# A change to a kernel

A Trainium2 kernel in raw Bass. Each change is traced through the code before it is run; then its result is given, and at the end why.

## The inputs

From the reference program:

~~~python
kernel_name = 'mk_macaron_d1_jaxref_r8_c54fbb'
_drawn_inputs = setup_inputs
def setup_inputs(seed: int=0):
    np.random.seed(seed)
    _w = jnp.asarray
    def _L0_attn_setup():
        import jax, jax.numpy as jnp
        import numpy as np
        key = jax.random.key(seed)
        ks = jax.random.split(key, 5)
        B, T, D = (4, 512, 128)
        x = jax.random.normal(ks[0], (B, T, D), dtype=jnp.float32)
        Wqkv = jax.random.normal(ks[1], (D, 3 * D), dtype=jnp.float32) * D ** (-0.5)
        bqkv = jax.random.normal(ks[2], (3 * D,), dtype=jnp.float32) * 0.02
        Wout = jax.random.normal(ks[3], (D, D), dtype=jnp.float32) * D ** (-0.5)
        bout = jax.random.normal(ks[4], (D,), dtype=jnp.float32) * 0.02
        return {'x': x, 'Wqkv': Wqkv, 'bqkv': bqkv, 'Wout': Wout, 'bout': bout}
    _L0_attn_in = _L0_attn_setup()
    def _L0_ffn_setup():
        import jax, jax.numpy as jnp
        import numpy as np
        N_EMBD = 128
        NUM_EXPERTS = 8
        TOP_K = 2
        D_FF = 4 * N_EMBD
        B, S = (4, 256)
        key = jax.random.key(seed)
        ks = jax.random.split(key, 7)
        scale = lambda fan_in: 1.0 / np.sqrt(fan_in)
        x = jax.random.normal(ks[0], (B, S, N_EMBD), dtype=jnp.float32)
        W_router = jax.random.normal(ks[1], (N_EMBD, NUM_EXPERTS), dtype=jnp.float32) * scale(N_EMBD)
        b_router = jnp.zeros((NUM_EXPERTS,), dtype=jnp.float32)
        W1 = jax.random.normal(ks[2], (NUM_EXPERTS, N_EMBD, D_FF), dtype=jnp.float32) * scale(N_EMBD)
        b1 = jnp.zeros((NUM_EXPERTS, D_FF), dtype=jnp.float32)
        W2 = jax.random.normal(ks[3], (NUM_EXPERTS, D_FF, N_EMBD), dtype=jnp.float32) * scale(D_FF)
        b2 = jnpp = jnp.zeros((NUM_EXPERTS, N_EMBD), dtype=jnp.float32)
        return {'x': x, 'W_router': W_router, 'b_router': b_router, 'W1': W1, 'b1': b1, 'W2': W2, 'b2': b2}
    _L0_ffn_in = _L0_ffn_setup()
    _d = {'L0_attn_x': _L0_attn_in['x'], 'L0_attn_Wqkv': _L0_attn_in['Wqkv'], 'L0_attn_bqkv': _L0_attn_in['bqkv'], 'L0_attn_Wout': _L0_attn_in['Wout'], 'L0_attn_bout': _L0_attn_in['bout'], 'L0_ffn_W_router': _L0_ffn_in['W_router'], 'L0_ffn_b_router': _L0_ffn_in['b_router'], 'L0_ffn_W1': _L0_ffn_in['W1'], 'L0_ffn_b1': _L0_ffn_in['b1'], 'L0_ffn_W2': _L0_ffn_in['W2'], 'L0_ffn_b2': _L0_ffn_in['b2']}
    _x0 = _d['L0_attn_x']
    _d['L0_attn_x'] = jax.random.normal(jax.random.fold_in(jax.random.key(seed), 1), (4, 512, 128), dtype=_x0.dtype)
    del _x0
    return _d
def setup_inputs(seed=0):
    import zlib
    import numpy as np
    out = dict(_drawn_inputs(seed))
    spreads = {'L0_ffn_b_router': (0.0, 0.1), 'L0_ffn_b1': (0.0, 0.1), 'L0_ffn_b2': (0.0, 0.1)}
    factors = {'L0_attn_bqkv': 2.812}
    for name, (base, spread) in spreads.items():
        noise = np.random.default_rng([zlib.crc32(name.encode()), seed]).standard_normal(out[name].shape)
        drawn = base * np.exp(spread * noise) if base else spread * noise
        out[name] = jnp.asarray(drawn.astype(out[name].dtype))
    for name, factor in factors.items():
        out[name] = (out[name] * factor).astype(out[name].dtype)
    return out
~~~

## The kernel

This version passes the check below. Parts that the changes do not touch are left out, as marked.

~~~python
from contextlib import ExitStack
import concourse.bass as bass
from concourse import mybir
P = 128
F32 = mybir.dt.float32
F16 = mybir.dt.float16
I32 = mybir.dt.int32
ALU = mybir.AluOpType
ACT = mybir.ActivationFunctionType
AX_X = mybir.AxisListType.X
# ... lines 11 to 18 stand in the diff
    E, _, FF = w1.shape
    CH = FF // P
    TB = SEQ // P
    NT = BATCH * TB
# ... lines 23 to 28 stand in the diff
    first = [sum(tiles[:u]) for u in range(U + 1)]
    MAXT = max(tiles)
    KMAX = max(len(bs) for _, bs in UNITS) * TB
# ... lines 32 to 40 stand in the diff
    GAP = 18
# ... lines 42 to 49 left out
        pick[u] = route1[UNITS[u][1][-1]] + ROUTE_LEN
# ... lines 51 to 64 left out
    down_at = {begin[u] + 2 * j + 2 * AHEAD + 1: (u, j) for u in range(U) for j in range(tiles[u])}
    def due(n, starts, k):
        return [i for i, t in starts.items() if n - t == k]
    x_v = x.rearrange("b (p j) d -> b p j d", j=TB)
    out_v = out.rearrange("b (p j) d -> b p j d", j=TB)
    ROOMS = 2
    room_tiles = [max(tiles[u] for u in range(U) if u % ROOMS == r) for r in range(ROOMS)]
    x_rows = [nc.dram_tensor(f"x_rows{r}", (room_tiles[r] * P, 2 * D), F16, kind="Internal").ap() for r in range(ROOMS)]
    y_rows = [nc.dram_tensor(f"y_rows{u}", (tiles[u] * P, D), F32, kind="Internal").ap() for u in range(U)]
    with ExitStack() as ctx:
        def sb(name, shape, dt=F32):
            return ctx.enter_context(nc.sbuf_tensor(name, shape, dt))
        def sem(name):
            return ctx.enter_context(nc.semaphore(name))
        bank = [ctx.enter_context(nc.psum_tensor(f"bank{i}", [P, 512], F32)) for i in range(8)]
        up_ps = bank[0:3]
        down_ps = bank[3]
# ... lines 82 to 89 stand in the diff
        ones_e = sb("ones_e", [P, E, E])
# ... lines 91 to 93 left out
        steps = sb("steps", [P, KMAX])
# ... lines 95 to 119 stand in the diff
        xnT = sb("xnT", [P, 2, GROUP])
        lg = sb("lg", [P, NT, E])
        t0 = sb("t0", [P, NT, E])
# ... lines 123 to 135 left out
        eid_f = sb("eid_f", [P, MAXT])
        slot_i = sb("slot_i", [P, LAYERS, 2, NT], I32)
        eid = sb("eid", [P, U, MAXT], I32)
        dlt = sb("dlt", [P, LAYERS, NT])
        ex = sb("ex", [P, LAYERS, NT])
        den = sb("den", [P, NT])
        wgt = sb("wgt", [P, LAYERS, 2, NT])
        xT = [sb(f"xT{i}", [P, 2, MAXT * P], F16) for i in range(3)]
        h_s = sb("h_s", [P, 3, 2, FF], F16)
# ... lines 145 to 151 stand in the diff
        wout_b = sb("wout_b", [P, 2, D])
        kv_sum = sb("kv_sum", [P, BATCH])
        a_mv = sb("a_mv", [P, NT, 2])
        a_stats = sb("a_stats", [P, NT, 6])
# ... lines 156 to 162 stand in the diff
        w2_room = w2_raw[:, :, :, :].rearrange("p e c d -> p (e c d)")
        a_xn = w1_room[:, 0:2 * GROUP].rearrange("p (b t d) -> p b t d", b=2, t=TB)
        a_xT = w1_room[:, 2 * GROUP:4 * GROUP].rearrange("p (b n) -> p b n", b=2)
        q32 = w1_room[:, 4 * GROUP:6 * GROUP].rearrange("p (b n) -> p b n", b=2)
        q_sq = w1_room[:, 6 * GROUP:8 * GROUP].rearrange("p (b n) -> p b n", b=2)
# ... lines 168 to 187 stand in the diff
        w2_lo = sem("w2_lo")
        b2_hi = sem("b2_hi")
        b2_ok = sem("b2_ok")
# ... lines 191 to 199 left out
        r_lgc = sem("r_lgc")
# ... lines 201 to 205 left out
        r_eid = sem("r_eid")
# ... lines 207 to 211 left out
        e_hi = sem("e_hi")
        e_lo = sem("e_lo")
        e_down = sem("e_down")
        e_y = sem("e_y")
        y_st = [sem(f"y_st{u}") for u in range(U)]
# ... lines 217 to 227 left out
        a_q = sem("a_q")
# ... lines 229 to 250 left out
        def stores(u):
            return (tiles[u] + 1) // 2
        block = ctx.enter_context(nc.Block())
        @block.sync
# ... lines 255 to 282 stand in the diff
                    sp.wait_ge(e_up, first[u - 2])
                for c, (k, m) in enumerate(chunks(u)):
                    sp.dma_start_transpose(xT[u % 3][:, :, k * P:m * P], x_rows[u % ROOMS][k * P:m * P, :]).then_inc(x_ld[u % 3][c], 16)
            def store_rows(u, k, m):
                sp.wait_ge(e_y, first[u] + m)
                sp.dma_start(y_rows[u][k * P:m * P, :].rearrange("(j p) d -> p j d", p=P), y_sb[u % 2][:, k:m, :]).then_inc(y_st[u], 16)
            def store_out(b):
                sp.wait_ge(c_done, order(1, b) + 1)
                sp.dma_start(out_v[b], res[:, b * TB:(b + 1) * TB, :]).then_inc(out_st, 16)
# ... lines 292 to 300 left out
            sp.wait_ge(out_st, 16 * BATCH)
# ... lines 302 to 319 stand in the diff
                            pattern=[[1, E], [-1, E]], channel_multiplier=0).then_inc(consts, 1)
            g.iota(iota_tile[:, :], [[1, MAXT]], base=0, channel_multiplier=0,
                   allow_small_or_imprecise_dtypes=True).then_inc(consts, 1)
            g.iota(prio[:, :], [[-1, E]], base=E, channel_multiplier=0,
# ... lines 324 to 335 stand in the diff
                pool.wait_ge(r_slot, u + 1)
                if u < ROOMS:
                    pool.wait_ge(x_blank[u], 16)
                else:
                    for c in range(len(chunks(u - ROOMS))):
                        pool.wait_ge(x_ld[(u - ROOMS) % 3][c], 16 * ((u - ROOMS) // 3 + 1))
                for t in range(bs[0] * TB, (bs[-1] + 1) * TB):
                    for c in range(2):
                        g.indirect_dma_start(x_rows[u % ROOMS], bass.IndirectOffsetOnAxis(ap=slot_i[:, l, c, t:t + 1], axis=0),
                                             x_s[:, t, :, :].rearrange("p h d -> p (h d)"), None,
                                             bounds_check=tiles[u] * P - 1, oob_is_err=False).then_inc(s_done[u], 16)
            def gather(u):
                l, bs = UNITS[u]
                pool.wait_ge(y_st[u], 16 * stores(u))
                for b in bs:
# ... lines 351 to 388 stand in the diff
            def route_norm(l, b, t):
                i = order(l, b)
                if t == 0:
                    act.wait_ge(r_s, i + 1)
                    if i >= 2:
# ... lines 394 to 400 stand in the diff
            def route_hi(l, b):
# ... lines 402 to 405 left out
                s.activation(x_s[:, b * TB:(b + 1) * TB, 0, :], xn[:, i % 2, :, :], ACT.Copy).then_inc(r_hi, 1)
            def route_xT(l, b):
# ... lines 408 to 411 left out
                s.activation(xnT[:, i % 2, :], ps_d[:, :], ACT.Copy).then_inc(r_xT, 1)
            def shares(l):
                act.wait_ge(r_dlt, sum(units_in[:l + 1]))
                s.activation(ex[:, l, :], dlt[:, l, :], ACT.Exp).then_inc(r_ex, 1)
            def hidden(u, j):
                q = first[u] + j
                act.wait_ge(e_up, q + 1)
# ... lines 419 to 433 stand in the diff
            def att_norm(b, t):
                if t == 0:
# ... lines 436 to 446 stand in the diff
            def att_xT(b):
                act.wait_ge(a_T, b + 1)
                if b >= 2:
                    act.wait_ge(a_q, b - 1)
                s.activation(a_xT[:, b % 2, :], ps_a[:, :], ACT.Copy).then_inc(a_xTc, 1)
            def att_v(b, h):
# ... lines 453 to 455 left out
                s.activation(v_sb[:, b % 2, 2 * h:2 * h + 2, :],
                             (ps_b, ps_c)[h][:, :].rearrange("p (t n) -> p t n", t=2)[:, :, D:2 * D], ACT.Copy).then_inc(a_v, 1)
# ... lines 458 to 465 left out
            def att_rk(b):
                act.wait_ge(a_kk, 2 * b + 2)
                s.activation(a_root[:, 1, b * TB:(b + 1) * TB], a_sq[:, 1, b * TB:(b + 1) * TB], ACT.Sqrt).then_inc(a_rk, 1)
            def att_q(b):
                act.wait_ge(a_q, b + 1)
                if b >= 2:
                    act.wait_ge(a_y, b - 1)
                s.activation(q32[:, b % 2, :], ps_a[:, :], ACT.Copy).then_inc(a_qe, 1)
            def att_qq(b):
                s.activation(q_sq[:, b % 2, :], ps_a[:, :], ACT.Square).then_inc(a_qe, 1)
# ... lines 476 to 482 stand in the diff
                        route_root(l, b)
# ... lines 484 to 487 left out
                    for b in due(n, starts, 7):
# ... lines 489 to 501 stand in the diff
                    att_norm(b, 0)
# ... lines 503 to 523 left out
                if n == share1:
# ... lines 525 to 532 stand in the diff
            count = [0]
            def link(ins):
# ... lines 535 to 552 stand in the diff
                i = order(l, b)
                for t in range(TB):
                    r = v.bn_stats(stats[:, i * TB + t, :], res[:, b * TB + t, :])
                link(r)
            def route_var(l, b):
# ... lines 558 to 560 left out
                link(r)
                v.tensor_scalar(sq[:, cols(l, b)], mv[:, cols(l, b), 1], EPS, None, ALU.add).then_inc(r_var, 1)
# ... lines 563 to 571 stand in the diff
                tt = slice(b * TB, (b + 1) * TB)
                dve.wait_ge(r_hi, i + 1)
# ... lines 574 to 580 stand in the diff
                N = len(bs) * TB
                pri = prio[:, :].unsqueeze(1).to_broadcast((P, N, E))
                if c == 0:
                    dve.wait_ge(r_lgc, order(l, bs[-1]) + 1)
# ... lines 585 to 620 left out
            def place_experts(u):
                n = tiles[u]
# ... lines 623 to 641 stand in the diff
                    dve.wait_ge(c_got[b], 16 * 2 * TB * (l + 1))
# ... lines 643 to 663 left out
            def att_var(b):
# ... lines 665 to 667 left out
                link(r)
                v.tensor_scalar(a_sq[:, 0, c], a_mv[:, c, 1], EPS, None, ALU.add).then_inc(a_var, 1)
# ... lines 670 to 679 stand in the diff
                    dve.wait_ge(wo_in, 32)
                v.tensor_tensor(res_b[:, b % 2, :, :], res[:, b * TB:(b + 1) * TB, :],
                                b_o[:, :].unsqueeze(1).to_broadcast((P, TB, D)), ALU.add).then_inc(a_rb, 1)
            def att_kxv(b, h):
# ... lines 684 to 686 left out
                v.tensor_tensor(kxv[:, b % 2, 2 * h:2 * h + 2, :],
                                (ps_b, ps_c)[h][:, :].rearrange("p (t n) -> p t n", t=2)[:, :, 0:D],
                                v_sb[:, b % 2, 2 * h:2 * h + 2, :], ALU.mult).then_inc(a_kxv, 1)
# ... lines 690 to 692 left out
            def att_weight(b):
# ... lines 694 to 698 left out
                v.tensor_scalar(wout_b[:, b % 2, :], wout[:, :], kv_sum[:, b:b + 1], None, ALU.mult).then_inc(a_w, 1)
            def att_out(b, h):
# ... lines 701 to 704 left out
                for t in (2 * h, 2 * h + 1):
                    k = b * TB + t
                    r = v.scalar_tensor_tensor(out=res[:, k, :], in0=ps_c[:, t * D:(t + 1) * D], scalar=a_rstd[:, 2, k:k + 1],
                                               in1=res_b[:, b % 2, t, :], op0=ALU.mult, op1=ALU.add)
# ... lines 709 to 716 stand in the diff
                        route_stats(l, b)
# ... lines 718 to 737 left out
                if n == share0 + 1:
# ... lines 739 to 749 stand in the diff
                            combine_first(l, b, k)
# ... lines 751 to 770 left out
                for b in due(n, att, 26):
# ... lines 772 to 798 stand in the diff
                pe.wait_ge(r_xn, i + 1)
# ... lines 800 to 806 stand in the diff
                    r = nc.tensor.transpose(ps_d[:, t * P:(t + 1) * P], xn[:, i % 2, t, :], ident[:, :])
# ... lines 808 to 816 stand in the diff
                pe.wait_ge(r_mask, u + 1)
# ... lines 818 to 820 left out
                for k in range(1, N + 1):
                    r = mm(o[:, k * E:(N + 1) * E], ones16[:, :], m[:, 0:(N + 1 - k) * E], start=False, stop=(k == N), skip_group_check=True)
                r.then_inc(r_pre, 1)
# ... lines 824 to 875 stand in the diff
            def att_kv(b, h):
                if h == 0:
                    pe.wait_ge(a_xTc, b + 1)
# ... lines 879 to 891 stand in the diff
                for t in range(TB):
                    mm(ps_b[:, t:t + 1], q_sq[:, b % 2, t * P:(t + 1) * P], ones[:, :], start=True, stop=True)
# ... lines 894 to 897 left out
            def att_project(b):
                pe.wait_ge(a_w, b + 1)
# ... lines 900 to 906 stand in the diff
                    for b in due(n, starts, 7):
                        route_turn(l, b)
                    for b in due(n, starts, 9):
# ... lines 910 to 919 stand in the diff
# ... lines 920 to 952 left out
~~~

## The check

Each version is built for the chip and then run in the instruction-level simulator with its race detector on. The run must end, and the outputs must be finite and agree with the reference within bounds. A version can fail by a data race, a semaphore race, a deadlock, NaN or inf, wrong values, a read of memory that it has not written, or a refusal by the build. The simulator fills memory that was never written with NaN and refuses most reads of bytes that still belong to an earlier tile.

## Change 1, to the kernel above

~~~diff
--- before.py
+++ after.py
@@ -11,8 +11,8 @@
 EPS = 1e-5
 W1_SCALE = 16.0
 W2_SCALE = 64.0
+HALVED = 0.5 / (W1_SCALE * W2_SCALE)
 FAR = -3.0e38
-OFFSET = 0.5
 UNITS = [(0, (0,)), (0, (1, 2)), (0, (3,)), (1, (0,)), (1, (1,)), (1, (2,)), (1, (3,))]
 def macaron(nc, x, w_qkv, b_qkv, w_out, b_out, w_router, b_router, w1, b1, w2, b2, out):
     BATCH, SEQ, D = x.shape
@@ -23,6 +23,7 @@
     LAYERS = 2
     GROUP = TB * D
     AHEAD = 2
+    HALF = E // 2
     assert D == P
     U = len(UNITS)
     tiles = [E + (2 * SEQ * len(bs) - E) // P for _, bs in UNITS]
@@ -32,9 +33,9 @@
     unit_of = {(l, b): u for u, (l, bs) in enumerate(UNITS) for b in bs}
     units_in = [sum(l == k for l, _ in UNITS) for k in range(LAYERS)]
     ROUTE_LEN, PICK_LEN, ATT_LEN = 11, 7, 27
-    route0 = {0: 0, 1: 11, 2: 15, 3: 26}
-    pick = {0: 11, 1: 26, 2: 37}
-    weight_at = {e: 14 + 2 * e for e in range(E)}
+    route0 = {0: 0, 1: 12, 2: 18, 3: 27}
+    pick = {0: 11, 1: 29, 2: 39}
+    weight_at = {(g, c): 19 + 8 * g + c for g in range(2) for c in range(CH)}
     begin = {0: 34}
     for u in range(1, U):
         begin[u] = begin[u - 1] + 2 * tiles[u - 1]
@@ -82,8 +83,6 @@
         ps_a, ps_b, ps_c, ps_d = bank[4:8]
         res = sb("res", [P, NT, D])
         ident = sb("ident", [P, P])
-        centre = sb("centre", [P, P])
-        lift = sb("lift", [1, P])
         before16 = sb("before16", [P, P], F16)
         ones16 = sb("ones16", [P, P], F16)
         ones = sb("ones", [P, 1])
@@ -95,25 +94,24 @@
         pick2 = sb("pick2", [P, P], F16)
         w1_raw = sb("w1_raw", [P, E, FF])
         w2_raw = sb("w2_raw", [P, E, CH, D])
-        w1_s = sb("w1_s", [P, E, 2, FF], F16)
-        w2_s = sb("w2_s", [P, E, CH, 2, D], F16)
+        w1_s = [[sb(f"w1_s{h}{c}", [P, E * P], F16) for c in range(CH)] for h in range(2)]
+        w2_s = [sb(f"w2_s{c}", [P, E * 2 * D], F16) for c in range(CH)]
         wr = sb("wr", [P, E])
-        wr_c = sb("wr_c", [P, E])
+        wr_top = sb("wr_top", [P, E])
+        b_r = sb("b_r", [P, E])
         wqkv = sb("wqkv", [P, 3 * D])
-        wqkv_c = sb("wqkv_c", [P, 3 * D])
+        wqkv_top = sb("wqkv_top", [P, 3 * D])
         wout = sb("wout", [P, D])
-        br_row = sb("br_row", [1, E])
-        bqkv_row = sb("bqkv_row", [1, 3 * D])
         b_o = sb("b_o", [P, D])
         b2_raw = sb("b2_raw", [64, E * D])
-        b2_s = sb("b2_s", [P, E, D], F16)
+        b2_s = sb("b2_s", [P, E * D], F16)
+        nought = sb("nought", [P, 2 * D], F16)
         R4 = LAYERS * BATCH * TB
         stats = sb("stats", [P, R4, 6])
         mv = sb("mv", [P, R4, 2])
         sq = sb("sq", [P, R4])
         root = sb("root", [P, R4])
         rstd = sb("rstd", [P, R4])
-        level = sb("level", [P, R4])
         shift = sb("shift", [P, R4])
         xn = sb("xn", [P, 2, TB, D])
         x_s = sb("x_s", [P, NT, 2, D], F16)
@@ -145,7 +143,7 @@
         y_sb = [sb(f"y_sb{i}", [P, MAXT, D]) for i in range(2)]
         pairs = sb("pairs", [P, E * FF])
         assert E * FF >= 8 * GROUP
-        b1_row = pairs[0:1, 0:E * FF]
+        w1_top = pairs[:, :].rearrange("p (e f) -> p e f", e=E)
         part, kxv, v_sb, res_b = (pairs[:, 2 * k * GROUP:2 * (k + 1) * GROUP].rearrange("p (b t d) -> p b t d", b=2, t=TB)
                                   for k in range(4))
         k_sq = sb("k_sq", [P, 2 * TB, D])
@@ -156,7 +154,6 @@
         a_sq = sb("a_sq", [P, 3, NT])
         a_root = sb("a_root", [P, 3, NT])
         a_rstd = sb("a_rstd", [P, 3, NT])
-        a_level = sb("a_level", [P, NT])
         a_shift = sb("a_shift", [P, NT])
         assert E * FF >= 8 * GROUP and E * CH * D >= 2 * BATCH * GROUP
         w1_room = w1_raw[:, :, :].rearrange("p e f -> p (e f)")
@@ -168,20 +165,20 @@
         back = w2_room[:, 0:2 * BATCH * GROUP].rearrange("p (b c t d) -> p b c t d", b=BATCH, c=2, t=TB)
         x_in = [sem(f"x_in{b}") for b in range(BATCH)]
         wr_in = sem("wr_in")
-        b1_in = sem("b1_in")
+        br_in = sem("br_in")
         qkv_in = sem("qkv_in")
+        bq_in = sem("bq_in")
         wo_in = sem("wo_in")
         b2_in = sem("b2_in")
-        w1_in = [sem(f"w1_in{e}") for e in range(E)]
-        w2_in = [sem(f"w2_in{e}") for e in range(E)]
+        w1_in = [sem(f"w1_in{g}") for g in range(2)]
+        w2_in = [sem(f"w2_in{g}") for g in range(2)]
+        b1_in = [sem(f"b1_in{g}") for g in range(2)]
         consts = sem("consts")
-        blank = sem("blank")
         x_blank = [sem(f"x_blank{r}") for r in range(ROOMS)]
-        wr_ps = sem("wr_ps")
         wr_ok = sem("wr_ok")
-        qkv_ps = sem("qkv_ps")
-        qkv_ok = sem("qkv_ok")
-        w1_ps = sem("w1_ps")
+        qkv_less = sem("qkv_less")
+        w1_less = sem("w1_less")
+        a_one = sem("a_one")
         w1_hi = sem("w1_hi")
         w1_lo = sem("w1_lo")
         w2_hi = sem("w2_hi")
@@ -255,28 +252,47 @@
         def _(sp):
             def row(ap):
                 return ap.rearrange("(a n) -> a n", a=1)
-            sp.dma_start(res[:, 0:TB, :], x_v[0]).then_inc(x_in[0], 16)
+            def load_x(b):
+                sp.dma_start(res[:, b * TB:(b + 1) * TB, :], x_v[b]).then_inc(x_in[b], 16)
+            def load_up(g):
+                es = slice(g * HALF, (g + 1) * HALF)
+                sp.dma_start(w1_raw[:, es, :], w1[es].rearrange("e d f -> d e f")).then_inc(w1_in[g], 16)
+                sp.dma_start(w1_top[:, es, :], w1[es, 0:1, :].rearrange("e a f -> a e f").to_broadcast((P, HALF, FF))).then_inc(w1_in[g], 16)
+            def load_down(g):
+                for e in range(g * HALF, (g + 1) * HALF):
+                    sp.dma_start(w2_raw[:, e, :, :], w2[e].rearrange("(c p) d -> p c d", p=P)).then_inc(w2_in[g], 16)
+            def load_blank(r):
+                if r == 0:
+                    sp.wait_ge(consts, 1)
+                sp.dma_start(x_rows[r].rearrange("(p j) d -> p j d", p=P),
+                             nought[:, :].unsqueeze(1).to_broadcast((P, room_tiles[r], 2 * D))).then_inc(x_blank[r], 16)
+            def load_b1(g):
+                es = slice(g * HALF, (g + 1) * HALF)
+                sp.wait_ge(w1_less, g + 1)
+                sp.dma_start(w1_raw[0:1, es, :], b1[es].rearrange("(a e) f -> a e f", a=1)).then_inc(b1_in[g], 16)
+            load_x(0)
             sp.dma_start(wr[:, :], w_router).then_inc(wr_in, 16)
-            sp.dma_start(br_row[:, :], row(b_router)).then_inc(wr_in, 16)
-            sp.dma_start(b1_row[:, :], b1.rearrange("(a e) f -> a (e f)", a=1)).then_inc(b1_in, 16)
-            for e in range(E):
-                sp.dma_start(w1_raw[:, e, :], w1[e]).then_inc(w1_in[e], 16)
-                sp.dma_start(w2_raw[:, e, :, :], w2[e].rearrange("(c p) d -> p c d", p=P)).then_inc(w2_in[e], 16)
-                if e < ROOMS:
-                    if e == 0:
-                        sp.wait_ge(blank, 1)
-                    sp.dma_start(x_rows[e].rearrange("(p j) d -> p (j d)", p=P),
-                                 y_sb[0][:, 0:room_tiles[e], :].rearrange("p j d -> p (j d)").bitcast(F16)).then_inc(x_blank[e], 16)
-                if e in (0, 1, 2):
-                    b = e + 1
-                    sp.dma_start(res[:, b * TB:(b + 1) * TB, :], x_v[b]).then_inc(x_in[b], 16)
-                if e == 1:
-                    for half in (0, 32):
-                        sp.dma_start(b2_raw[half:half + 1, :], b2.rearrange("(a e) d -> a (e d)", a=1)).then_inc(b2_in, 16)
+            sp.dma_start(wr_top[:, :], w_router[0:1, :].to_broadcast((P, E))).then_inc(wr_in, 16)
+            sp.dma_start(b_r[:, :], row(b_router).to_broadcast((P, E))).then_inc(br_in, 16)
+            load_up(0)
+            load_x(1)
+            load_down(0)
+            load_blank(0)
+            load_x(2)
+            load_b1(0)
+            for half in (0, 32):
+                sp.dma_start(b2_raw[half:half + 1, :], b2.rearrange("(a e) d -> a (e d)", a=1)).then_inc(b2_in, 16)
+            load_up(1)
+            load_x(3)
+            load_down(1)
+            load_blank(1)
             sp.dma_start(wqkv[:, :], w_qkv).then_inc(qkv_in, 16)
-            sp.dma_start(bqkv_row[:, :], row(b_qkv)).then_inc(qkv_in, 16)
+            sp.dma_start(wqkv_top[:, :], w_qkv[0:1, :].to_broadcast((P, 3 * D))).then_inc(qkv_in, 16)
             sp.dma_start(wout[:, :], w_out).then_inc(wo_in, 16)
             sp.dma_start(b_o[:, :], row(b_out).to_broadcast((P, D))).then_inc(wo_in, 16)
+            load_b1(1)
+            sp.wait_ge(qkv_less, 1)
+            sp.dma_start(wqkv[0:1, :], row(b_qkv)).then_inc(bq_in, 16)
             def load_sorted(u):
                 sp.wait_ge(s_done[u], 16 * 2 * TB * len(UNITS[u][1]))
                 if u >= 3:
@@ -302,18 +318,15 @@
         @block.gpsimd
         def _(pool):
             g = nc.gpsimd
+            g.memset(nought[:, :], 0.0).then_inc(consts, 1)
             g.memset(ident[:, :], 0.0).then_inc(consts, 1)
+            g.memset(xn[:, :, :, 0:1], 1.0).then_inc(consts, 1)
             g.memset(ones16[:, :], 1.0).then_inc(consts, 1)
             g.memset(ones[:, :], 1.0).then_inc(consts, 1)
             g.memset(ones_e[:, :, :], 1.0).then_inc(consts, 1)
-            g.memset(lift[:, :], 1.0 / (D * OFFSET)).then_inc(consts, 1)
-            g.memset(pick2[:, :], 0.0).then_inc(consts, 1)
-            g.memset(b2_s[:, :, :], 0.0).then_inc(consts, 1)
-            pool.wait_ge(consts, 7)
+            pool.wait_ge(consts, 6)
             g.affine_select(out=ident[:, :], in_=ident[:, :], compare_op=ALU.not_equal, fill=1.0, base=0,
                             pattern=[[-1, P]], channel_multiplier=1).then_inc(consts, 1)
-            pool.wait_ge(consts, 8)
-            g.tensor_scalar(centre[:, :], ident[:, :], -1.0 / D, None, ALU.add).then_inc(consts, 1)
             g.affine_select(out=before16[:, :], in_=ones16[:, :], compare_op=ALU.is_gt, fill=0.0, base=0,
                             pattern=[[1, P]], channel_multiplier=-1).then_inc(consts, 1)
             g.affine_select(out=before_e[:, :, :], in_=ones_e[:, :, :], compare_op=ALU.is_gt, fill=0.0, base=0,
@@ -324,12 +337,23 @@
                    allow_small_or_imprecise_dtypes=True).then_inc(consts, 1)
             g.iota(steps[:, :], [[P, KMAX]], base=0, channel_multiplier=0,
                    allow_small_or_imprecise_dtypes=True).then_inc(consts, 1)
-            pool.wait_ge(consts, 14)
+            pool.wait_ge(consts, 12)
             g.memset(steps[:, 0:1], -1.0).then_inc(consts, 1)
-            pool.wait_ge(consts, 15)
+            g.memset(b2_raw[:, :], 0.0).then_inc(consts, 1)
+            g.memset(b2_s[:, :], 0.0).then_inc(consts, 1)
+            g.memset(pick2[:, :], 0.0).then_inc(consts, 1)
+            pool.wait_ge(consts, 16)
             g.memset(pick2[0:1, :], W1_SCALE * W2_SCALE / 16.0).then_inc(consts, 1)
-            pool.wait_ge(consts, 16)
+            pool.wait_ge(consts, 17)
             g.memset(pick2[32:33, :], W1_SCALE * W2_SCALE / 16.0).then_inc(consts, 1)
+            def weight_up_less(g_):
+                pool.wait_ge(w1_in[g_], 32)
+                for e in range(g_ * HALF, (g_ + 1) * HALF):
+                    r = g.tensor_tensor(w1_raw[:, e, :], w1_raw[:, e, :], w1_top[:, e, :], ALU.subtract)
+                r.then_inc(w1_less, 1)
+            def carry_one():
+                pool.wait_ge(w1_lo, 2 * CH)
+                g.memset(a_xn[:, :, :, 0:1], 1.0).then_inc(a_one, 1)
             def scatter(u):
                 l, bs = UNITS[u]
                 pool.wait_ge(r_lo, order(l, bs[-1]) + 1)
@@ -351,38 +375,41 @@
                     if l:
                         pool.wait_ge(c_done, order(0, b) + 1)
                     else:
-                        pool.wait_ge(w2_lo, E)
+                        pool.wait_ge(w2_lo, 2 * CH)
                     for t in range(TB):
                         for c in range(2):
                             g.indirect_dma_start(back[:, b, c, t, :], None, y_rows[u],
                                                  bass.IndirectOffsetOnAxis(ap=slot_i[:, l, c, b * TB + t:b * TB + t + 1], axis=0)
                                                  ).then_inc(c_got[b], 16)
+            pool.wait_ge(consts, 18)
+            weight_up_less(0)
             for n in range(TICKS):
                 for u in due(n, pick, PICK_LEN):
                     scatter(u)
+                    if u == 0:
+                        weight_up_less(1)
+                    if u == 1:
+                        carry_one()
                 for u in range(U):
                     if n == begin[u] + 2 * tiles[u] + 5:
                         gather(u)
         @block.scalar
         def _(act):
             s = nc.scalar
-            def weight_up_hi(e):
-                act.wait_ge(w1_ps, e + 1)
-                s.activation(w1_s[:, e, 0, :], (ps_b, ps_c)[e % 2][:, :], ACT.Copy, scale=W1_SCALE).then_inc(w1_hi, 1)
-            def weight_down_hi(e):
-                act.wait_ge(w2_in[e], 16)
-                s.activation(w2_s[:, e, :, 0, :], w2_raw[:, e, :, :], ACT.Copy, scale=W2_SCALE).then_inc(w2_hi, 1)
-            def fold_router():
-                act.wait_ge(wr_ps, 1)
-                s.activation(wr_c[:, :], ps_d[:, 0:E], ACT.Copy).then_inc(wr_ok, 1)
-            def fold_qkv():
-                act.wait_ge(qkv_ps, 1)
-                s.activation(wqkv_c[:, :], ps_a[:, 0:3 * D], ACT.Copy).then_inc(qkv_ok, 1)
+            def weight_hi(g, c):
+                if c == 0:
+                    act.wait_ge(b1_in[g], 16)
+                es = slice(g * HALF, (g + 1) * HALF)
+                s.activation(w1_s[0][c][:, :].rearrange("p (e f) -> p e f", e=E)[:, es, :], w1_raw[:, es, c * P:(c + 1) * P],
+                             ACT.Copy, scale=W1_SCALE).then_inc(w1_hi, 1)
+                if c == 0:
+                    act.wait_ge(w2_in[g], 16 * HALF)
+                s.activation(w2_s[c][:, :].rearrange("p (e h d) -> p e h d", e=E, h=2)[:, es, 0, :], w2_raw[:, es, c, :],
+                             ACT.Copy, scale=W2_SCALE).then_inc(w2_hi, 1)
             def split_b2():
                 act.wait_ge(b2_in, 32)
-                act.wait_ge(consts, 17)
-                s.activation(b2_s[0:1, :, :].rearrange("p e d -> p (e d)"), b2_raw[0:1, :], ACT.Copy, scale=16.0).then_inc(b2_hi, 1)
-                s.activation(b2_s[32:33, :, :].rearrange("p e d -> p (e d)"), b2_raw[32:33, :], ACT.Copy, scale=16.0).then_inc(b2_hi, 1)
+                act.wait_ge(consts, 18)
+                s.activation(b2_s[0:33, :], b2_raw[0:33, :], ACT.Copy, scale=16.0).then_inc(b2_hi, 1)
             def route_root(l, b):
                 act.wait_ge(r_var, order(l, b) + 1)
                 s.activation(root[:, cols(l, b)], sq[:, cols(l, b)], ACT.Sqrt).then_inc(r_dev, 1)
@@ -394,7 +421,7 @@
                         act.wait_ge(r_T, i - 1)
                         act.wait_ge(r_lo, i - 1)
                 for k in (t, t + 1):
-                    r = s.activation(xn[:, i % 2, k, :], res[:, b * TB + k, :], ACT.Identity,
+                    r = s.activation(xn[:, i % 2, k, 1:D], res[:, b * TB + k, 1:D], ACT.Identity,
                                      scale=rstd[:, i * TB + k:i * TB + k + 1], bias=shift[:, i * TB + k:i * TB + k + 1])
                 if t:
                     r.then_inc(r_xn, 1)
@@ -419,15 +446,6 @@
                 if q >= 3:
                     act.wait_ge(e_down, q - 2)
                 s.activation(h_s[:, q % 3, 0, :], up_ps[q % 3][:, :], ACT.Relu).then_inc(e_hi, 1)
-            def expert_out(u, j):
-                q = first[u] + j
-                act.wait_ge(e_down, q + 1)
-                if u == 0:
-                    for r in range(ROOMS):
-                        act.wait_ge(x_blank[r], 16)
-                if u >= 2:
-                    act.wait_ge(y_st[u - 2], 16 * stores(u - 2))
-                s.activation(y_sb[u % 2][:, j, :], down_ps[:, 0:D], ACT.Copy, scale=1.0 / (W1_SCALE * W2_SCALE)).then_inc(e_y, 1)
             def att_root(b):
                 act.wait_ge(a_var, b + 1)
                 s.activation(a_root[:, 0, b * TB:(b + 1) * TB], a_sq[:, 0, b * TB:(b + 1) * TB], ACT.Sqrt).then_inc(a_dev, 1)
@@ -436,11 +454,11 @@
                     act.wait_ge(a_s, b + 1)
                     if b >= 2:
                         act.wait_ge(a_T, b - 1)
-                    else:
-                        act.wait_ge(w1_ps, E)
+                    elif b == 0:
+                        act.wait_ge(a_one, 1)
                 for k in (t, t + 1):
                     i = b * TB + k
-                    r = s.activation(a_xn[:, b % 2, k, :], res[:, i, :], ACT.Identity,
+                    r = s.activation(a_xn[:, b % 2, k, 1:D], res[:, i, 1:D], ACT.Identity,
                                      scale=a_rstd[:, 0, i:i + 1], bias=a_shift[:, i:i + 1])
                 if t:
                     r.then_inc(a_n, 1)
@@ -476,7 +494,6 @@
             def att_rq(b):
                 act.wait_ge(a_sum, b + 1)
                 s.activation(a_root[:, 2, b * TB:(b + 1) * TB], ps_b[:, 0:TB], ACT.Sqrt).then_inc(a_rq, 1)
-            fold_router()
             for n in range(TICKS):
                 for l, starts in ((0, route0), (1, route1)):
                     for b in due(n, starts, 3):
@@ -489,13 +506,10 @@
                         route_hi(l, b)
                     for b in due(n, starts, 8):
                         route_xT(l, b)
-                for e in due(n, weight_at, 1):
-                    weight_up_hi(e)
-                    weight_down_hi(e)
-                    if e == 1:
+                for g, c in due(n, weight_at, 0):
+                    weight_hi(g, c)
+                    if (g, c) == (0, CH - 1):
                         split_b2()
-                    if e == E - 1:
-                        fold_qkv()
                 for b in due(n, att, 8):
                     att_root(b)
                 for b in due(n, att, 10):
@@ -525,8 +539,6 @@
                     shares(1)
                 if n in up_at:
                     hidden(*up_at[n])
-                if n in down_at:
-                    expert_out(*down_at[n])
         @block.vector
         def _(dve):
             v = nc.vector
@@ -535,18 +547,26 @@
                 count[0] += 1
                 ins.then_inc(chain, 1)
                 dve.wait_ge(chain, count[0])
-            def weight_up_lo(e):
-                dve.wait_ge(w1_hi, e + 1)
-                v.scalar_tensor_tensor(out=w1_s[:, e, 1, :], in0=(ps_b, ps_c)[e % 2][:, :], scalar=W1_SCALE, in1=w1_s[:, e, 0, :],
+            def fold_router():
+                dve.wait_ge(wr_in, 32)
+                v.tensor_tensor(wr[:, :], wr[:, :], wr_top[:, :], ALU.subtract).then_inc(wr_ok, 1)
+            def fold_qkv():
+                dve.wait_ge(qkv_in, 32)
+                v.tensor_tensor(wqkv[:, :], wqkv[:, :], wqkv_top[:, :], ALU.subtract).then_inc(qkv_less, 1)
+            def weight_lo(g, c):
+                es = slice(g * HALF, (g + 1) * HALF)
+                dve.wait_ge(w1_hi, g * CH + c + 1)
+                hi, lo = (w1_s[h][c][:, :].rearrange("p (e f) -> p e f", e=E)[:, es, :] for h in range(2))
+                v.scalar_tensor_tensor(out=lo, in0=w1_raw[:, es, c * P:(c + 1) * P], scalar=W1_SCALE, in1=hi,
                                        op0=ALU.mult, op1=ALU.subtract).then_inc(w1_lo, 1)
-            def weight_down_lo(e):
-                dve.wait_ge(w2_hi, e + 1)
-                v.scalar_tensor_tensor(out=w2_s[:, e, :, 1, :], in0=w2_raw[:, e, :, :], scalar=W2_SCALE, in1=w2_s[:, e, :, 0, :],
+                dve.wait_ge(w2_hi, g * CH + c + 1)
+                hi, lo = (w2_s[c][:, :].rearrange("p (e h d) -> p e h d", e=E, h=2)[:, es, h, :] for h in range(2))
+                v.scalar_tensor_tensor(out=lo, in0=w2_raw[:, es, c, :], scalar=W2_SCALE, in1=hi,
                                        op0=ALU.mult, op1=ALU.subtract).then_inc(w2_lo, 1)
             def split_b2():
-                dve.wait_ge(b2_hi, 2)
-                lo = b2_s[32:33, :, :].rearrange("p e d -> p (e d)")
-                v.scalar_tensor_tensor(out=lo, in0=b2_raw[32:33, :], scalar=16.0, in1=lo, op0=ALU.mult, op1=ALU.subtract).then_inc(b2_ok, 1)
+                dve.wait_ge(b2_hi, 1)
+                v.scalar_tensor_tensor(out=b2_s[32:33, :], in0=b2_raw[32:33, :], scalar=16.0, in1=b2_s[32:33, :],
+                                       op0=ALU.mult, op1=ALU.subtract).then_inc(b2_ok, 1)
             def route_stats(l, b):
                 if l == 0:
                     dve.wait_ge(x_in[b], 16)
@@ -563,9 +583,8 @@
             def route_scale(l, b):
                 c = cols(l, b)
                 dve.wait_ge(r_dev, order(l, b) + 1)
-                v.scalar_tensor_tensor(out=level[:, c], in0=root[:, c], scalar=-OFFSET, in1=mv[:, c, 0], op0=ALU.mult, op1=ALU.add)
                 link(v.reciprocal(rstd[:, c], root[:, c]))
-                v.scalar_tensor_tensor(out=shift[:, c], in0=level[:, c], scalar=-1.0, in1=rstd[:, c],
+                v.scalar_tensor_tensor(out=shift[:, c], in0=mv[:, c, 0], scalar=-1.0, in1=rstd[:, c],
                                        op0=ALU.mult, op1=ALU.mult).then_inc(r_s, 1)
             def route_lo(l, b):
                 i = order(l, b)
@@ -574,7 +593,10 @@
                 v.tensor_tensor(x_s[:, tt, 1, :], xn[:, i % 2, :, :], x_s[:, tt, 0, :], ALU.subtract).then_inc(r_lo, 1)
             def route_logits(l, b):
                 dve.wait_ge(r_lg, order(l, b) + 1)
-                v.tensor_copy(lg[:, b * TB:(b + 1) * TB, :], ps_d[:, 0:TB * E].rearrange("p (t e) -> p t e", e=E)).then_inc(r_lgc, 1)
+                if l == 0 and b == 0:
+                    dve.wait_ge(br_in, 16)
+                v.tensor_tensor(lg[:, b * TB:(b + 1) * TB, :], ps_d[:, 0:TB * E].rearrange("p (t e) -> p t e", e=E),
+                                b_r[:, :].unsqueeze(1).to_broadcast((P, TB, E)), ALU.add).then_inc(r_lgc, 1)
             def choose(u, c):
                 l, bs = UNITS[u]
                 tt = span(u)
@@ -623,19 +645,25 @@
                 link(v.tensor_tensor(t3[0:1, 0:n, :], iota_tile[0:1, 0:n].unsqueeze(2).to_broadcast((1, n, E - 1)),
                                      start_t[0:1, 1:E].unsqueeze(1).to_broadcast((1, n, E - 1)), ALU.is_ge))
                 link(v.tensor_reduce(eid_f[0:1, 0:n], t3[0:1, 0:n, :], AX_X, ALU.add))
-                v.tensor_copy(eid[0:1, u, 0:n], eid_f[0:1, 0:n]).then_inc(r_eid, 1)
+                v.tensor_scalar(eid[0:1, u, 0:n], eid_f[0:1, 0:n], float(P), None, ALU.mult).then_inc(r_eid, 1)
             def weights(l):
                 dve.wait_ge(r_ex, l + 1)
                 link(v.tensor_scalar(den[:, :], ex[:, l, :], 1.0, None, ALU.add))
                 link(v.reciprocal(den[:, :], den[:, :]))
-                v.tensor_scalar(wgt[:, l, 0, :], den[:, :], 0.5, None, ALU.mult)
-                link(v.scalar_tensor_tensor(out=wgt[:, l, 1, :], in0=den[:, :], scalar=0.5, in1=ex[:, l, :],
+                v.tensor_scalar(wgt[:, l, 0, :], den[:, :], HALVED, None, ALU.mult)
+                link(v.scalar_tensor_tensor(out=wgt[:, l, 1, :], in0=den[:, :], scalar=HALVED, in1=ex[:, l, :],
                                             op0=ALU.mult, op1=ALU.mult))
             def residual(u, j):
                 q = first[u] + j
                 dve.wait_ge(e_hi, q + 1)
                 v.scalar_tensor_tensor(out=h_s[:, q % 3, 1, :], in0=up_ps[q % 3][:, :], scalar=0.0, in1=h_s[:, q % 3, 0, :],
                                        op0=ALU.max, op1=ALU.subtract).then_inc(e_lo, 1)
+            def expert_out(u, j):
+                q = first[u] + j
+                dve.wait_ge(e_down, q + 1)
+                if u >= 2:
+                    dve.wait_ge(y_st[u - 2], 16 * stores(u - 2))
+                v.tensor_reduce(y_sb[u % 2][:, j, :], down_ps[:, 0:2 * D].rearrange("p (h d) -> p d h", h=2), AX_X, ALU.add).then_inc(e_y, 1)
             def combine_first(l, b, h):
                 i = order(l, b)
                 if h == 0:
@@ -670,10 +698,8 @@
             def att_scale(b):
                 c = slice(b * TB, (b + 1) * TB)
                 dve.wait_ge(a_dev, b + 1)
-                v.scalar_tensor_tensor(out=a_level[:, c], in0=a_root[:, 0, c], scalar=-OFFSET, in1=a_mv[:, c, 0],
-                                       op0=ALU.mult, op1=ALU.add)
                 link(v.reciprocal(a_rstd[:, 0, c], a_root[:, 0, c]))
-                v.scalar_tensor_tensor(out=a_shift[:, c], in0=a_level[:, c], scalar=-1.0, in1=a_rstd[:, 0, c],
+                v.scalar_tensor_tensor(out=a_shift[:, c], in0=a_mv[:, c, 0], scalar=-1.0, in1=a_rstd[:, 0, c],
                                        op0=ALU.mult, op1=ALU.mult).then_inc(a_s, 1)
             def att_bias(b):
                 if b == 0:
@@ -709,8 +735,8 @@
                 if h:
                     r.then_inc(a_res, 1)
                     dve.wait_ge(a_res, b + 1)
-            v.memset(y_sb[0][:, 0:max(room_tiles), :], 0.0).then_inc(blank, 1)
-            dve.wait_ge(consts, 17)
+            fold_router()
+            dve.wait_ge(consts, 18)
             for n in range(TICKS):
                 for l, starts in ((0, route0), (1, route1)):
                     for b in due(n, starts, 0):
@@ -739,11 +765,12 @@
                     weights(0)
                 if n == share1 + 1:
                     weights(1)
-                for e in due(n, weight_at, 1):
-                    weight_up_lo(e)
-                    weight_down_lo(e)
-                    if e == 1:
+                for g, c in due(n, weight_at, 0):
+                    weight_lo(g, c)
+                    if (g, c) == (0, CH - 1):
                         split_b2()
+                    if (g, c) == (1, CH - 1):
+                        fold_qkv()
                 for l, starts in ((0, att), (1, final)):
                     for k in range(2):
                         for b in due(n, starts, k):
@@ -772,27 +799,11 @@
                     att_out(b, 1)
                 if n in up_at:
                     residual(*up_at[n])
+                if n in down_at:
+                    expert_out(*down_at[n])
         @block.tensor
         def _(pe):
             mm = nc.tensor.matmul
-            def fold_router():
-                pe.wait_ge(consts, 17)
-                pe.wait_ge(wr_in, 32)
-                mm(ps_d[:, 0:E], centre[:, :], wr[:, :], start=True, stop=False)
-                mm(ps_d[:, 0:E], lift[0:1, :], br_row[0:1, :], start=False, stop=True).then_inc(wr_ps, 1)
-            def fold_up(e):
-                pe.wait_ge(w1_in[e], 16)
-                if e == 0:
-                    pe.wait_ge(b1_in, 16)
-                if e >= 2:
-                    pe.wait_ge(w1_lo, e - 1)
-                o = (ps_b, ps_c)[e % 2]
-                mm(o[:, :], centre[:, :], w1_raw[:, e, :], start=True, stop=False)
-                mm(o[:, :], lift[0:1, :], b1_row[0:1, e * FF:(e + 1) * FF], start=False, stop=True).then_inc(w1_ps, 1)
-            def fold_qkv():
-                pe.wait_ge(qkv_in, 32)
-                mm(ps_a[:, 0:3 * D], centre[:, :], wqkv[:, :], start=True, stop=False)
-                mm(ps_a[:, 0:3 * D], lift[0:1, :], bqkv_row[0:1, :], start=False, stop=True).then_inc(qkv_ps, 1)
             def route_turn(l, b):
                 i = order(l, b)
                 u = unit_of[(l, b)]
@@ -800,7 +811,7 @@
                 if i:
                     pe.wait_ge(r_lgc, i)
                 else:
-                    pe.wait_ge(wr_ok, 1)
+                    pe.wait_ge(consts, 18)
                 if u:
                     pe.wait_ge(r_base, u)
                 for t in range(TB):
@@ -808,9 +819,11 @@
                 r.then_inc(r_T, 1)
             def route_logits(l, b):
                 i = order(l, b)
+                if i == 0:
+                    pe.wait_ge(wr_ok, 1)
                 pe.wait_ge(r_xT, i + 1)
                 for t in range(TB):
-                    r = mm(ps_d[:, t * E:(t + 1) * E], xnT[:, i % 2, t * P:(t + 1) * P], wr_c[:, :], start=True, stop=True)
+                    r = mm(ps_d[:, t * E:(t + 1) * E], xnT[:, i % 2, t * P:(t + 1) * P], wr[:, :], start=True, stop=True)
                 r.then_inc(r_lg, 1)
             def count_up(u):
                 N = len(UNITS[u][1]) * TB
@@ -824,52 +837,45 @@
             def load_experts(u):
                 pe.wait_ge(r_eid, u + 1)
                 out_e = []
-                for j in range(0, tiles[u], 8):
+                for j in range(0, tiles[u], 16):
                     out_e += nc.values_load_multi_w_load_instructions(
-                        eid[0:1, u, j:min(j + 8, tiles[u])], engines=(mybir.EngineType.PE,), min_val=0, max_val=E - 1,
-                        skip_runtime_bounds_check_because="an expert is a count of at most E - 1 starts")[1]
+                        eid[0:1, u, j:min(j + 16, tiles[u])], engines=(mybir.EngineType.PE,), min_val=0, max_val=(E - 1) * P,
+                        skip_runtime_bounds_check_because="an expert is a count of at most E - 1 starts, and P times that")[1]
                 return out_e
             def product_up(u, j, e):
                 q = first[u] + j
-                pe.wait_ge(w1_lo, min(j, E - 1) + 1)
+                if u == 0 and j in (0, HALF):
+                    pe.wait_ge(w1_lo, CH * (1 + j // HALF))
                 for c, (k, m) in enumerate(chunks(u)):
                     if j == k:
                         pe.wait_ge(x_ld[u % 3][c], 16 * (u // 3 + 1))
-                if q >= 3:
-                    pe.wait_ge(e_lo, q - 2)
                 x_hi, x_lo = xT[u % 3][:, 0, j * P:(j + 1) * P], xT[u % 3][:, 1, j * P:(j + 1) * P]
                 for c in range(CH):
                     o = up_ps[q % 3][:, c * P:(c + 1) * P]
-                    w = [w1_s[:, bass.ds(e, 1), h, c * P:(c + 1) * P].rearrange("p a f -> p (a f)") for h in range(2)]
-                    mm(o, w[0], x_hi, start=True, stop=False)
-                    mm(o, w[0], x_lo, start=False, stop=False)
-                    r = mm(o, w[1], x_hi, start=False, stop=True)
+                    hi, lo = (w1_s[h][c][:, bass.ds(e, P)] for h in range(2))
+                    mm(o, hi, x_hi, start=True, stop=False)
+                    mm(o, hi, x_lo, start=False, stop=False)
+                    r = mm(o, lo, x_hi, start=False, stop=True)
                 r.then_inc(e_up, 1)
             def product_down(u, j, e):
                 q = first[u] + j
-                if u == 0:
-                    pe.wait_ge(w2_lo, min(j, E - 1) + 1)
+                if u == 0 and j in (0, HALF):
+                    pe.wait_ge(w2_lo, CH * (1 + j // HALF))
+                if q == 0:
                     pe.wait_ge(b2_ok, 1)
-                if q >= 1:
+                    pe.wait_ge(e_lo, 1)
+                else:
                     pe.wait_ge(e_y, q)
-                pe.wait_ge(e_hi, q + 1)
-                o = down_ps[:, 0:D]
-                mm(o, pick2[:, :], b2_s[:, bass.ds(e, 1), :].rearrange("p a d -> p (a d)"), start=True, stop=False)
                 for c in range(CH):
-                    for h in range(2):
-                        w = w2_s[:, bass.ds(e, 1), c, h, :].rearrange("p a d -> p (a d)")
-                        mm(o, h_s[:, q % 3, 0, c * P:(c + 1) * P], w, start=False, stop=False)
-                pe.wait_ge(e_lo, q + 1)
-                for c in range(CH):
-                    w = w2_s[:, bass.ds(e, 1), c, 0, :].rearrange("p a d -> p (a d)")
-                    r = mm(o, h_s[:, q % 3, 1, c * P:(c + 1) * P], w, start=False, stop=(c == CH - 1))
-                r.then_inc(e_down, 1)
+                    w = w2_s[c][:, bass.ds(2 * e, 2 * D)]
+                    mm(down_ps[:, 0:2 * D], h_s[:, q % 3, 0, c * P:(c + 1) * P], w, start=(c == 0), stop=False, skip_group_check=True)
+                    mm(down_ps[:, 0:D], h_s[:, q % 3, 1, c * P:(c + 1) * P], w2_s[c][:, bass.ds(2 * e, D)], start=False, stop=False,
+                       skip_group_check=True)
+                mm(down_ps[:, 0:D], pick2[:, :], b2_s[:, bass.ds(e, D)], start=False, stop=True, skip_group_check=True).then_inc(e_down, 1)
             def att_turn(b):
                 pe.wait_ge(a_n, b + 1)
                 if b:
                     pe.wait_ge(a_qe, 2 * b)
-                else:
-                    pe.wait_ge(qkv_ok, 1)
                 for t in range(TB):
                     r = nc.tensor.transpose(ps_a[:, t * P:(t + 1) * P], a_xn[:, b % 2, t, :], ident[:, :])
                 r.then_inc(a_T, 1)
@@ -879,13 +885,13 @@
                     if b:
                         pe.wait_ge(a_res, b)
                     else:
-                        pe.wait_ge(w1_lo, E)
+                        pe.wait_ge(bq_in, 16)
                 for t in (2 * h, 2 * h + 1):
-                    r = mm((ps_b, ps_c)[h][:, (t % 2) * 2 * D:(t % 2 + 1) * 2 * D], a_xT[:, b % 2, t * P:(t + 1) * P], wqkv_c[:, D:3 * D],
+                    r = mm((ps_b, ps_c)[h][:, (t % 2) * 2 * D:(t % 2 + 1) * 2 * D], a_xT[:, b % 2, t * P:(t + 1) * P], wqkv[:, D:3 * D],
                            start=True, stop=True)
                 r.then_inc(a_kvm, 1)
             def att_query(b):
-                mm(ps_a[:, :], wqkv_c[:, 0:D], a_xT[:, b % 2, :], start=True, stop=True).then_inc(a_q, 1)
+                mm(ps_a[:, :], wqkv[:, 0:D], a_xT[:, b % 2, :], start=True, stop=True).then_inc(a_q, 1)
             def att_sums(b):
                 pe.wait_ge(a_kk, 2 * b + 2)
                 pe.wait_ge(a_qe, 2 * b + 2)
@@ -900,7 +906,6 @@
                 for t in range(TB):
                     r = mm(ps_c[:, t * D:(t + 1) * D], q32[:, b % 2, t * P:(t + 1) * P], wout_b[:, b % 2, :], start=True, stop=True)
                 r.then_inc(a_y, 1)
-            fold_router()
             e_of = {}
             for n in range(TICKS):
                 for l, starts in ((0, route0), (1, route1)):
@@ -910,10 +915,6 @@
                         route_logits(l, b)
                 for u in due(n, pick, 3):
                     count_up(u)
-                for e in due(n, weight_at, 0):
-                    fold_up(e)
-                    if e == E - 1:
-                        fold_qkv()
                 for b in due(n, att, 12):
                     att_turn(b)
                 for h in range(2):
~~~

### Trace

1. Diff in order.
   - Constants: `HALVED` in, `OFFSET` out; `HALF = 4`; new ticks in `route0`, `pick`, `weight_at`.
   - SBUF: `centre`, `lift`, `wr_c`, `wqkv_c`, bias rows and levels go; `wr_top`, `b_r`, `wqkv_top`, `nought` come; `w1_s`, `w2_s` become per-chunk tiles; `pairs` is viewed as `w1_top`.
   - Semaphores: `w1_in`, `w2_in`, `b1_in` per half; `br_in`, `bq_in`, `qkv_less`, `w1_less`, `a_one` added.
   - SP: loads regrouped. Pool: constants, `weight_up_less`, `carry_one`.
   - ACT: `weight_hi`, norms write columns 1:D, `expert_out` leaves.
   - DVE: subtractions, `weight_lo`, bias add, eid times P, `expert_out` as a reduce.
   - PE: folds removed; `product_up` and `product_down` drop waits; qkv and router read in-place weights.

2. Algebra. Normalized features sum to zero, so the sum over k of xn_k W_k equals the sum over k>=1 of xn_k (W_k - W_0). Subtracting the top row leaves row 0 zero. With column 0 set to 1, row 0 can hold the bias: `load_b1` puts b1 there and `wqkv[0:1, :]` gets b_qkv. The router keeps a zero row and adds `b_r` afterwards. All three come out equal to the reference form.

3. `consts` count. Six memsets, then `wait_ge(consts, 6)`. ident select 7, before16 8, before_e 9, iota_tile 10, prio 11, steps 12, matching the wait for 12. steps memset 13, b2_raw 14, b2_s 15, pick2 16, its rows 17 and 18. SP's wait for 1 means `nought`: each Q7 core takes Pool instructions in order, so that completion is first.

4. Does the b2 DMA race with the memset of `b2_raw`? SP issues it after `load_b1(0)`, whose `sp.wait_ge(w1_less, g + 1)` is met only after Pool's `wait_ge(consts, 18)`. That orders it. ACT then copies rows 0:33 (rows 1 to 31 zero), and DVE rewrites row 32 after `b2_hi` 1. pick2 rows 0 and 32 hold 64, and 64*16 gives 1024*b2, the scale that `HALVED` removes.

5. Who orders column 0 of `xn` before ACT's `route_hi` reads it? DVE waits `consts` 18 before its loop; `route_scale` then raises `r_s`, which `route_norm` awaits. PE waits 18 itself. For `a_xn`, `carry_one` waits `w1_lo` 8, so all reads of `w1_raw` are over, and `att_norm(0, 0)` waits `a_one`. Batches 1 to 3 follow on the same ACT queue.

6. Weight chain, g=0. Two DMAs bring `w1_in[0]` to 32; Pool subtracts four experts and raises `w1_less`; SP writes row 0; `b1_in[0]` reaches 16; ACT at ticks 19 to 22; DVE behind `w1_hi`. `w2_in` needs 64 from four DMAs. For g=1 (ticks 27 to 30), `weight_up_less(1)` follows `scatter(0)` at tick 18, which needs `x_blank[0]`, issued by SP ahead of any `w1_less` wait. SP's `qkv_less` wait needs DVE tick 30, which needs `load_b1(1)`, issued just before that wait. `load_sorted(0)` is first needed at tick 34. No cycle.

7. PE's gate for weights: j=0 waits 4, j=4 waits 8. Tiles 0 to 3 of unit 0 use experts up to 3, as the old `min(j, E - 1) + 1` assumed.

8. `product_up` loses `e_lo >= q - 2`. Can bank q%3 be overwritten before `residual(q-3)` reads it? The definition of `up_at` is left out; the form of `down_at` puts downs 2*AHEAD+1 = 5 ticks after begin+2j. Up for q at 2j follows the down for q-3 at 2j-1 on PE. For q=3, `product_down(0)` waited `e_lo` 1. For q=10, `product_down(7)` waited `e_y` 7, raised by `expert_out(6)` at DVE tick 17, queued after `residual(7)` at tick 14. DVE is strict FIFO, so the read is over.

9. `product_down` loses `e_hi` and `e_lo` for q>=1. For q=1, `e_y >= 1` comes from `expert_out(0)` at begin+5, after `residual(1)` at begin+2, which itself awaited `e_hi`. At a unit boundary where `begin[u] = begin[u - 1] + 2 * tiles[u - 1]` still holds, the spacing is kept: `expert_out(q-1)` falls at begin[u]+3 and `residual(q)` at begin[u]. An idle stretch between units would break this chain, but the printed line leaves none; left-out lines 42 to 64 cannot be judged.

10. `h_s[q % 3]` reuse is still held by `act.wait_ge(e_down, q - 2)`. `down_ps` is rewritten only after `e_y >= q`, so bank 3 sees no PE/DVE overlap.

11. Accumulation in `down_ps`. At c=0, `start` on columns 0:256 clears the bank and sets those bits. Every later matmul adds, to 0:256 or 0:128. The Trainium skill on PSUM says a matmul without `first_mm` adds where the bit is set, and that `last_mm` has no effect. The upper half gets no `stop`, but `skip_group_check=True` is given, and `count_up` likewise ends on a narrower slice. The reduce sums h_hi*w_lo with the rest.

12. Indices. eid is at most 896. `ds(e, P)` ends at 1024 = E*P; `ds(2 * e, 2 * D)` ends at 1792+256 = 2048; `ds(e, D)` on b2 ends at 1024. Loads of 15, or 16+7, registers replace loads of at most 8; the total of live values is unchanged, and the Trainium skill does not say what limit one load has.

13. DVE taking over `expert_out`: at tick n it waits for `product_down`, which needs the `expert_out` of two ticks earlier. It stands last in the tick, so nothing PE needs before it is queued behind it. `y_st[u - 2]` guards `y_sb`; the dropped `x_blank` waits belonged to `y_sb[0]` as blank source, now `nought`.

14. Reused rooms. `part`, `kxv` and the others overlie `w1_top`, whose last reads come before `w1_less`, then `b1_in`, `w1_hi`, and DVE's wait at tick 30. `back` overlies `w2_raw` and gather waits `w2_lo` 8. `att_kv(0)` waits `bq_in`, which follows `qkv_less`. PE's router product waits `wr_ok`.

15. New ticks: route b=2 ends at 29 = `pick[1]`; b=3 ends at 38, before 39. `route_turn(0, 3)` at tick 34 waits `r_base` 2, with count at 32, so DVE can supply it; the exact tick of base is left out. Space shrinks: 1536 bytes of bias row, `centre` and `lift` outweigh `nought` and the small tiles.

16. Forecast: no printed line yields a fault. The riskiest access is `product_down` reading `h_s` with only `pe.wait_ge(e_y, q)`, closed by DVE queue order where `begin` is contiguous. The residual doubts are the unseen schedule lines and the 16-wide register load. A pass is expected.

Verdict before the run: it passes the check (chance of passing: 77 in 100).

### Result

The version passed the check. It also gave the right result on a Trainium2 chip.

## Why change 1 passed

A near version deadlocked:

~~~text
DeadlockException: Deadlock detected!
simulate(): machine quiescent with 54 timeline(s) still parked — deadlock:
  core 0 I-1515: parked on SemWait { wait: SyncWait { sync_type: semaphore, id: 141, ant_name: Some("r_pre"), wait_mode: sem_ge_imm, wait_value: Some(2), wait_reg: None }, receive_overhead_ns: 7 }
  core 0 I-2669: parked on SemWait { wait: SyncWait { sync_type: semaphore, id: 142, ant_name: Some("r_base"), wait_mode: sem_ge_imm, wait_value: Some(2), wait_reg: None }, receive_overhead_ns: 29 }
[cut]
~~~

From that version to this one:

~~~diff
--- before.py
+++ after.py
@@ -34,6 +34,6 @@
     units_in = [sum(l == k for l, _ in UNITS) for k in range(LAYERS)]
     ROUTE_LEN, PICK_LEN, ATT_LEN = 11, 7, 27
-    route0 = {0: 0, 1: 12, 2: 18, 3: 24}
-    pick = {0: 11, 1: 29, 2: 36}
+    route0 = {0: 0, 1: 12, 2: 18, 3: 27}
+    pick = {0: 11, 1: 29, 2: 39}
     weight_at = {(g, c): 19 + 8 * g + c for g in range(2) for c in range(CH)}
     begin = {0: 34}
~~~

The place most easily broken is the order of two PE instructions that depend on each other through another engine. `route_turn(l, b)` waits `pe.wait_ge(r_base, u)`. For layer 0, batch 3 the unit is 2, so it needs `r_base` at 2. `count_up(u)` ends in `r.then_inc(r_pre, 1)`, and the second increment comes from `count_up(1)`.

PE issues `route_turn` at `due(n, starts, 7)` and `count_up` at `due(n, pick, 3)`. In this version `3: 27` puts the turn at tick 34 and `1: 29` puts the count at tick 32, so the count comes first.

The near version had `3: 24`, so the turn came at tick 31, ahead of the count at 32 on the same PE queue. Its message shows both ends: I-2669 parked on `r_base` at 2, which is this PE wait, and I-1515 parked on `r_pre` at 2. I-1515 is likely the DVE step that goes on to raise `r_base`; its lines are left out. PE could not reach the matmuls that raise `r_pre`.

The rule comes from the code: PE waits in program order, so an increment that a wait depends on must not stand behind it. The kernel before change 1 had the turn at 33 and the count at 29. The change of `pick[2]` to 39 follows batch 3, whose route now ends at 38.

The trace in hindsight. Step 15 decided it: "`route_turn(0, 3)` at tick 34 waits `r_base` 2, with count at 32" is the pair on which the near version stopped, and the recount agrees. Step 15 left the tick of `r_base` to unseen lines; the pass settles that it is raised in time. Steps 8 and 9 took the form of `up_at` from `down_at`, and step 7 took the expert bound from the old waits. The pass, and the right result on the chip, settle these for the inputs run, and also the 16-wide register load doubted in steps 12 and 16.

To carry over. When the start ticks of a hand-made schedule move, recompute for each engine the tick of every wait and of the instruction on that same queue that feeds it through another engine. The feeder must be issued first.
